# A change to a kernel

A Trainium2 kernel in raw Bass. Each change is traced through the code before it is run; then its result is given, and at the end why.

## The inputs

From the reference program:

~~~python
kernel_name = 'mk_prb_d1_jaxref_r8_6bbae1'
~~~

The reference program's inputs, by name, type and shape:

~~~text
L0_attn_x: float32 [32, 256, 128]
L0_attn_Wq: float32 [128, 128]
L0_attn_Wk: float32 [128, 128]
L0_attn_Wv: float32 [128, 128]
L0_attn_Wo: float32 [128, 128]
L0_ffn_ln1_w: float32 [128]
L0_ffn_ln1_b: float32 [128]
L0_ffn_in_proj_w: float32 [384, 128]
L0_ffn_in_proj_b: float32 [384]
L0_ffn_out_proj_w: float32 [128, 128]
L0_ffn_out_proj_b: float32 [128]
L0_ffn_ln2_w: float32 [128]
L0_ffn_ln2_b: float32 [128]
L0_ffn_router_w: float32 [8, 128]
L0_ffn_w1: float32 [8, 128, 256]
L0_ffn_w2: float32 [8, 256, 128]
~~~

## The kernel

This version passes the check below. Parts that the changes do not touch are left out, as marked.

~~~python
from contextlib import ExitStack
import concourse.bass as bass
from concourse import mybir
F32 = mybir.dt.float32
BF16 = mybir.dt.bfloat16
F16 = mybir.dt.float16
U32 = mybir.dt.uint32
I32 = mybir.dt.int32
ALU = mybir.AluOpType
ACT = mybir.ActivationFunctionType
AX = mybir.AxisListType
P = 128
NB, NS, E = 32, 256, 128
H = 16
D = E // H
EPS = 1e-5
ST = NS // P
FEAT = D + 1
ROWS = 32
TILE_ROWS = P // ROWS
HG = H // TILE_ROWS
HALF = HG // 2
SHIFT = 3 * FEAT
SPARTS = 2
# ... lines 25 to 27 left out
UNIT = 2.0 ** 14
SLOT = 16
# ... lines 30 to 38 stand in the diff
SEQ = 32
GPOS = TILES * QUAD
GROUPS = NS // GPOS
TOK = TILES * P
NE, FF = 8, 256
FC = FF // P
MASKED = -1.0e30
H2_TOP, W1_TOP = 2.0 ** 4, 2.0 ** 14
TOPK = 2
COLS = TOPK * TILES
BLK = 512
SUBS = BLK // P
BLOCKS = TOPK * NB * NS // BLK + NE
CAP = NB * NS + BLK
XROWS = NE * (CAP + BLK)
GATE = 2 * E
ROWW = GATE + 2
# ... lines 56 to 62 stand in the diff
    if not isinstance(b, int):
        return (True,) * 5
    return tuple(0 <= b + d < NB for d in range(-1, 4))
def first_steps(step, before={}):
# ... lines 67 to 80 left out
def leading(b, p, h):
    prev, cur, nxt, prep, norm = present(b)
    if h + LEAD < H:
        return nxt, b + 1, 1 - p, h + LEAD
# ... lines 85 to 92 stand in the diff
    with eng.Fori(0, GROUPS // 2 - 2) as i:
# ... lines 94 to 99 left out
        self.count = 0
    def next(self):
        self.count += 1
        return self.count
def attention_and_experts_kernel(nc, x, Wq, Wk, Wv, Wo, ln1_w, ln1_b, in_w_t, in_b, out_w_t, out_b,
                                 ln2_w, ln2_b, router_t, w1, w2, out):
    ctx = ExitStack()
    with ctx:
        def sb(name, shape, dt=F32):
            return ctx.enter_context(nc.sbuf_tensor(name, shape, dt))
        def sem(name):
            return ctx.enter_context(nc.semaphore(name))
        out_base = nc.dram_tensor("out_base", (NB, NS, E), F32).ap()
        token_rows = nc.dram_tensor("token_rows", (XROWS, ROWW // 2), U32).ap()
        expert_out = nc.dram_tensor("expert_out", (XROWS, E), U32).ap()
        weight_rows = nc.dram_tensor("weight_rows", (NE * P, WROW // 2), U32).ap()
        places = nc.dram_tensor("places", (NS, NB, TOPK), U32).ap()
        bank = [ctx.enter_context(nc.psum_tensor(f"bank{i}", [P, 512], F32)) for i in range(8)]
# ... lines 118 to 120 left out
        misc = bank[6:8]
        quad_scores, seq_bank, head_bank, tail_bank = bank[0:4], bank[4:6], bank[6], bank[7]
        turn_bank, up_bank, down_bank = misc, bank[3:5], bank[0:2]
        ident = sb("ident", [P, P])
# ... lines 125 to 129 left out
        norm = sb("norm", [P, 2])
# ... lines 131 to 140 left out
        wo = sb("wo", [P, E])
        x_in = [sb(f"x_in{p}", [P, ST, E]) for p in range(2)]
# ... lines 143 to 158 stand in the diff
        shift = [sb(f"shift{k}", [P, ST, SPARTS, TILE_ROWS, HALF], F16) for k in range(2)]
        shiftT = [sb(f"shiftT{k}", [SROWS, NS], F16) for k in range(2)]
# ... lines 161 to 164 left out
        oT_all = sb("oT_all", [P, NS])
        z_out = [sb(f"z_out{p}", [P, ST, E]) for p in range(2)]
        in_wT = sb("in_wT", [P, 3 * E])
        in_bT = sb("in_bT", [P, 3])
# ... lines 169 to 180 left out
        causal = sb("causal", [P, H, SEQ], BF16)
        index8 = sb("index8", [P, TILES, NE])
        below = sb("below", [P, P], BF16)
        onesb = sb("onesb", [P, P], BF16)
        xg = [sb(f"xg{p}", [P, TILES, E]) for p in range(2)]
# ... lines 186 to 198 stand in the diff
        gqT = sb("gqT", [P, TOK])
        Kexp = sb("Kexp", [P, GPOS, QUAD, SEQ])
        Vexp = sb("Vexp", [P, TILES, H, QUAD, FEAT])
# ... lines 202 to 208 left out
        x1 = sb("x1", [P, TILES, E])
# ... lines 210 to 216 stand in the diff
        hn2T = sb("hn2T", [P, TOK])
# ... lines 218 to 239 left out
        count = sb("count", [1, NE])
# ... lines 241 to 250 left out
        table = sb("table", [1, 2, BLOCKS], I32)
        ending = sb("ending", [1, NE], I32)
        xrow = [sb(f"xrow{k}", [P, SUBS, ROWW], F16) for k in range(XBUFS)]
# ... lines 254 to 263 stand in the diff
        s_ident = sem("s_ident")
        s_pool = sem("s_pool")
        s_setup = sem("s_setup")
        s_vones = sem("s_vones")
        s_zeroed = sem("s_zeroed")
        s_bvw = sem("s_bvw")
        s_dve = sem("s_dve")
# ... lines 271 to 288 left out
        s_half_ps, s_half = ([sem(f"{n}{k}") for k in range(2)] for n in ("s_half_ps", "s_half"))
        s_shift = [sem(f"s_shift{k}") for k in range(2)]
# ... lines 291 to 303 left out
        s_pr_ps = sem("s_pr_ps")
# ... lines 305 to 311 stand in the diff
        s_masks = sem("s_masks")
# ... lines 313 to 318 left out
        s_gr = sem("s_gr")
# ... lines 320 to 323 left out
        s_gq_ps = sem("s_gq_ps")
        s_gq = sem("s_gq")
# ... lines 326 to 329 left out
        s_sc = sem("s_sc")
# ... lines 331 to 359 left out
        s_table = sem("s_table")
        s_bx = [sem(f"s_bx{k}") for k in range(XBUFS)]
        s_turn_ps = sem("s_turn_ps")
        s_turned = sem("s_turned")
        s_up = sem("s_up")
# ... lines 365 to 371 stand in the diff
            own = Own()
            pool.memset(minus_half[:], -0.5).then_inc(s_pool, 1)
            pool.wait_ge(s_pool, own.next())
            pool.memset(epsilon[:], EPS).then_inc(s_pool, 1)
# ... lines 376 to 392 left out
            def normalise_x(n, p):
# ... lines 394 to 396 left out
                pool.tensor_tensor(rstd[:], mv[:, :, 1], epsilon[:, 0:ST], ALU.add).then_inc(s_pool, 1)
                pool.wait_ge(s_pool, own.next())
                pool.tensor_tensor(rstd[:], rstd[:], minus_half[:, 0:ST], ALU.pow).then_inc(s_pool, 1)
                pool.wait_ge(s_pool, own.next())
                for st in range(ST):
# ... lines 402 to 411 stand in the diff
                pool.tensor_tensor(sq[:].rearrange(flat), eight, eight, ALU.mult).then_inc(s_pool, 1)
                pool.wait_ge(s_pool, own.next())
                pool.tensor_tensor(sq[:, :, :, 0:4], sq[:, :, :, 0:4], sq[:, :, :, 4:8],
                                   ALU.add).then_inc(s_pool, 1)
                pool.wait_ge(s_pool, own.next())
                pool.tensor_tensor(sq[:, :, :, 0:2], sq[:, :, :, 0:2], sq[:, :, :, 2:4],
                                   ALU.add).then_inc(s_pool, 1)
                pool.wait_ge(s_pool, own.next())
                pool.tensor_tensor(sq[:, :, :, 0], sq[:, :, :, 0], sq[:, :, :, 1], ALU.add).then_inc(s_pool, 1)
                pool.wait_ge(s_pool, own.next())
# ... lines 422 to 433 stand in the diff
                var = gmv[:, :, 1]
# ... lines 435 to 464 stand in the diff
            def scatter(n, p, lo, hi):
# ... lines 466 to 471 left out
            def add_x(n, p):
# ... lines 473 to 476 left out
                pool.tensor_tensor(acc[p][:], x1[:], xa[p][:], ALU.add).then_inc(s_acc, 1)
            def low_part(n, p):
                pool.wait_ge(s_hi, n + 1)
# ... lines 480 to 491 stand in the diff
                if late:
# ... lines 493 to 536 stand in the diff
                pool.wait_ge(s_pool, own.next())
# ... lines 538 to 562 left out
                for q in range(QUAD):
                    pool.memset(Vexp[q * SEQ:(q + 1) * SEQ, :, :, q, D:D + 1], 1.0).then_inc(s_vones, 1)
# ... lines 565 to 574 stand in the diff
                return pe.matmul(o, l, r, start=start, stop=stop, skip_group_check=True)
            def half16(m):
                return misc[m][:].bitcast(F16)
# ... lines 578 to 584 left out
            def project_qk(n, p):
# ... lines 586 to 589 left out
                for st in range(ST):
                    ins = mm(out[:, st], xnT[p][:, st * P:(st + 1) * P], wqk[:].rearrange("p a h d -> p a (h d)"))
                ins.then_inc(s_qk_ps, 1)
            def project_v(n, p):
# ... lines 594 to 600 stand in the diff
                    if isinstance(n, int) and n == 0:
                        pe.wait_ge(s_vexp, GROUPS)
                        pe.wait_ge(s_zeroed, 2)
                for a in range(2):
# ... lines 605 to 611 stand in the diff
                return slice(ROWS * (h % TILE_ROWS), ROWS * (h % TILE_ROWS + 1)), h // TILE_ROWS
# ... lines 613 to 657 left out
            def merge_transposes(b):
                pe.wait_ge(s_on, b + 1)
                for st in range(ST):
# ... lines 661 to 672 stand in the diff
                for st in range(ST):
                    ins = pe.transpose(half16(1)[0:SROWS, st * P:(st + 1) * P],
                                       shift[k][:, st].rearrange("p j r g -> p (j r g)"), identh[:])
# ... lines 676 to 744 left out
            def h2_transposes(n):
                pe.wait_ge(s_h2s, n + 1)
                for t in range(TILES):
                    ins = pe.transpose(tail_bank[:, t * P:(t + 1) * P], h2s[:, t, :], ident[:])
                ins.then_inc(s_h2_ps, 1)
            def router_logits(n):
                pe.wait_ge(s_h2, n + 1)
                for t in range(TILES):
                    ins = mm(tail_bank[:, t * NE:(t + 1) * NE], hn2T[:, t * P:(t + 1) * P], router[:])
                ins.then_inc(s_lg_ps, 1)
            def ranks(n):
                pe.wait_ge(s_pick, n + 1)
                mm(tail_bank[:, 0:(COLS + 1) * NE], below[:], pick[:].rearrange("p j e -> p (j e)"), stop=False)
                for j in range(COLS):
                    ins = mm(tail_bank[:, (j + 1) * NE:(COLS + 1) * NE].rearrange("p (j e) -> p j e", e=NE), onesb[:],
# ... lines 760 to 773 stand in the diff
                    ranks(g - 1)
                if isinstance(g, int) and g == -1:
                    expert_setup()
                if head:
                    causal_scores(g + 1)
# ... lines 779 to 786 stand in the diff
# ... lines 787 to 839 left out
            def step(b, p):
                prev, cur, nxt, prep, norm = present(b)
                for h in range(H):
# ... lines 843 to 852 left out
                    if h == PE_AT["half1"] and nxt:
                        if isinstance(b, int) and b < 2:
# ... lines 855 to 861 stand in the diff
                        else:
                            pe.wait_ge(s_z, b - 1)
# ... lines 864 to 866 left out
                    if h == PE_AT["half0"] and prep:
                        if prev:
# ... lines 869 to 879 stand in the diff
# ... lines 880 to 909 left out
        def _(dve):
# ... lines 911 to 957 left out
            def half_out(n, p, k):
                dve.wait_ge(s_half_ps[k], n + 1)
                if positive(H * (n - 2) + 8 * k + 8):
                    dve.wait_ge(s_col, H * (n - 2) + 8 * k + 8)
                dve.tensor_copy(QKT[p][:, :, HALF * k:HALF * (k + 1), :],
                                misc[0][:].bitcast(F16).rearrange("p (a g s) -> p a g s", a=2, g=HALF)
                                ).then_inc(s_half[k], 1)
# ... lines 965 to 972 left out
            def split_shift(n, k):
                dve.wait_ge(s_max, H * n + 8 * k + 8)
                if positive(n):
# ... lines 976 to 986 stand in the diff
                dve.reciprocal(rsum[:], src[:, :, D]).then_inc(s_dve, 1)
                dve.wait_ge(s_dve, own.next())
                if positive(b):
                    dve.wait_ge(s_oa_ps, b)
                dst = o_nat[:].rearrange("p s j d -> p (s j) d")
                dve.tensor_tensor(dst, src[:, :, 0:D], rsum[:].unsqueeze(2).broadcast_to([P, 2 * ST * 8, D]),
                                  ALU.mult).then_inc(s_on, 1)
            def group_statistics(n, p):
                dve.wait_ge(s_xg[p], n * 32 + (64 - 32 * p))
                if positive(n):
                    dve.wait_ge(s_gr, n)
                for t in range(TILES):
                    ins = dve.bn_stats(gstats[:, t, :], xg[p][:, t, :])
                ins.then_inc(s_dve, 1)
                dve.wait_ge(s_dve, own.next())
# ... lines 1002 to 1012 stand in the diff
                    dve.wait_ge(s_sc, 4 * n + r + 1)
# ... lines 1014 to 1026 left out
            def causal_normalise(n):
                for k in range(2):
                    dve.wait_ge(s_spv, 2 * n + k + 1)
                    src = seq_bank[k][:, 0:8 * QUAD * FEAT].rearrange("p (h n c) -> p h n c", h=8, n=QUAD)
                    dve.reciprocal(srec[k][:], src[:, :, :, D]).then_inc(s_dve, 1)
                    dve.wait_ge(s_dve, own.next())
                    if positive(n):
                        dve.wait_ge(s_a_ps, n)
                    for q in range(QUAD):
                        ins = dve.tensor_tensor(so_nat[:, q, 8 * k:8 * k + 8, :], src[:, :, q, 0:D],
                                                srec[k][:, :, q].unsqueeze(2).broadcast_to([P, 8, D]), ALU.mult)
                    ins.then_inc(s_son, 1)
# ... lines 1039 to 1056 left out
            def high_part(n, p):
                dve.wait_ge(s_h2s, n + 1)
                if positive(n * 64 - 64 * p):
                    dve.wait_ge(s_scat[p], n * 64 - 64 * p)
                dve.tensor_copy(rows[p][:, 0, :, 0:E], h2s[:]).then_inc(s_hi, 1)
# ... lines 1062 to 1088 left out
            def make_spots(n, p):
# ... lines 1090 to 1101 left out
                dve.tensor_reduce(spotf[:], spot[:], AX.X, ALU.add).then_inc(s_dve, 1)
                dve.wait_ge(s_dve, own.next())
                if positive(n * 32 - 32 * p):
# ... lines 1105 to 1121 stand in the diff
                if isinstance(g, int) and g == -1:
# ... lines 1123 to 1141 stand in the diff
                for r in range(1, QUAD):
                    dve.tensor_copy(causal[r * SEQ:(r + 1) * SEQ], causal[0:SEQ])
# ... lines 1144 to 1180 left out
            def block_table():
# ... lines 1182 to 1220 left out
                dve.tensor_copy(table[:, 1, :], owner[:]).then_inc(s_table, 1)
            def turn_out(i):
# ... lines 1223 to 1225 left out
                dve.tensor_copy(turned[i % 2][:].rearrange("p a s -> p (a s)"),
# ... lines 1227 to 1236 stand in the diff
                for i in range(BLOCKS):
                    if i + 1 < BLOCKS:
# ... lines 1239 to 1242 left out
            def step(b, p):
                prev, cur, nxt, prep, norm = present(b)
                own.count = 0
                dve.sem_clear(s_dve)
# ... lines 1247 to 1270 stand in the diff
                    dve.wait_ge(s_dve, own.next())
# ... lines 1272 to 1278 stand in the diff
            zero()
# ... lines 1280 to 1285 left out
        def _(act):
# ... lines 1287 to 1328 left out
            def shift_out(n, k):
                act.wait_ge(s_sht_ps[k], n + 1)
                if positive(16 * SHIFT_DMAS * n):
                    act.wait_ge(s_shd[k], 16 * SHIFT_DMAS * n)
                act.copy(shiftT[k][:], misc[1][:].bitcast(F16)[0:SROWS, 0:NS]).then_inc(s_sht[k], 1)
            def hn_out(n):
# ... lines 1335 to 1337 left out
                if positive(n):
# ... lines 1339 to 1344 stand in the diff
                    if isinstance(n, int) and n == 0:
                        act.wait_ge(s_masks, 1)
                    if positive(4 * n):
                        act.wait_ge(s_sc, 4 * n)
# ... lines 1349 to 1364 left out
            def causal_exp(n, r):
# ... lines 1366 to 1368 left out
                act.activation(sprob[:, r], sdiff[:, r], ACT.Exp, scale=float(D) ** -0.5).then_inc(s_sprob, 1)
            def normalise_group(n, p):
                act.wait_ge(s_gr, n + 1)
                act.wait_ge(s_xg[p], n * 32 + (64 - 32 * p))
# ... lines 1373 to 1386 stand in the diff
                if positive(n):
# ... lines 1388 to 1399 left out
            def h2_out(n):
# ... lines 1401 to 1403 left out
                act.activation(hn2T[:], tail_bank[:], ACT.Identity, bias=ln2b[:, 0:1],
                               scale=ln2w_top[:, 0:1]).then_inc(s_h2, 1)
            def router_exp(n):
                act.wait_ge(s_top, n + 1)
                if positive(n):
# ... lines 1409 to 1417 stand in the diff
                    expand_k(g + 1, 0, 2)
                if late:
# ... lines 1420 to 1447 left out
            def step(b, p):
                prev, cur, nxt, prep, norm = present(b)
                for h in range(H):
                    if cur:
                        probabilities(b, h)
                    if h == ACT_AT["copy_out"] and prev:
# ... lines 1454 to 1461 stand in the diff
                        merged_out(b - 1)
                    if h == ACT_AT["output"] and prev:
# ... lines 1464 to 1475 left out
        def _(sp):
# ... lines 1477 to 1480 left out
            def place_shift(n, p, k):
                sp.wait_ge(s_sht[k], n + 1)
# ... lines 1483 to 1496 stand in the diff
            def load_x_group(n, p):
                if positive(n - 1):
                    sp.wait_ge(s_gxb, n - 1)
                for q in range(QUAD):
                    sp.dma_start(xg[p][q * SEQ:(q + 1) * SEQ], token(x, n, q)).then_inc(s_xg[p], 16)
# ... lines 1502 to 1510 left out
            def store_places(n, p):
                sp.wait_ge(s_spot, n + 1)
                with nc.allow_non_contiguous_dma(reason="a token's places, by position"):
                    for q in range(QUAD):
                        for k in range(TOPK):
                            sp.dma_start(places.rearrange("(g t q) b k -> g q k b t", t=TILES, q=QUAD)[n, q, k],
# ... lines 1517 to 1527 stand in the diff
                    sp.dma_start(weight_rows.rearrange("(e p) c -> p e c", p=P), wts[:].bitcast(U32)).then_inc(s_wput, 16)
                if head:
# ... lines 1530 to 1561 left out
            def load_block(i):
                k = i % XBUFS
                if i >= XBUFS:
                    sp.wait_ge(s_y, i - XBUFS + 1)
                at = sp.value_load(table[0:1, 0, i:i + 1], min_val=0, max_val=XROWS - BLK)
                of = sp.value_load(table[0:1, 1, i:i + 1], min_val=0, max_val=(NE - 1) * P)
# ... lines 1568 to 1578 stand in the diff
            def blocks():
# ... lines 1580 to 1584 left out
                sp.wait_ge(s_table, 1)
# ... lines 1586 to 1609 stand in the diff
                sp.wait_ge(s_placed[p], 64 * 2 * GROUPS // 2)
# ... lines 1611 to 1617 stand in the diff
# ... lines 1618 to 1636 left out
~~~

## The check

Each version is built for the chip and then run in the instruction-level simulator with its race detector on. The run must end, and the outputs must be finite and agree with the reference within bounds. A version can fail by a data race, a semaphore race, a deadlock, NaN or inf, wrong values, a read of memory that it has not written, or a refusal by the build. The simulator fills memory that was never written with NaN and refuses most reads of bytes that still belong to an earlier tile.

## Change 1, to the kernel above

~~~diff
--- before.py
+++ after.py
@@ -30,9 +30,9 @@
 BLOCK = SLOT + FEAT
 VCOLS = SLOT + H * BLOCK
 LEAD = 4
-PE_AT = dict(half1=0, out=3, merge=5, half0=8, project=11, v=2, shift0=6, x=9, qk=11, shift1=14)
-DVE_AT = dict(half1=1, statistics=0, out=4, shift0=5, half0=9, shift1=12)
-ACT_AT = dict(copy_out=2, v=3, merged=6, shift0=7, x=10, features=12, output=13, shift1=15)
+PE_AT = dict(half1=0, out=3, merge=6, half0=8, project=11, v=2, shift0=7, x=10, qk=12, shift1=15)
+DVE_AT = dict(half1=0, out=2, shift0=4, half0=7, shift1=12, statistics=14)
+ACT_AT = dict(shift1=0, copy_out=2, v=3, merged=7, shift0=8, x=10, output=12, features=13)
 PE_PV = (5, 9, 13, 1)
 TILES = 4
 QUAD = 4
@@ -56,7 +56,7 @@
 W2_AT = 2 * FF
 BIAS_AT = W2_AT + 2 * FC * E
 WROW = BIAS_AT + 2 * FC
-XBUFS = 3
+XBUFS, YBUFS = 6, 3
 def positive(count):
     return not isinstance(count, int) or count > 0
 def present(b):
@@ -85,8 +85,8 @@
     return prep, b + 2, p, h + LEAD - H
 def group_present(g):
     if not isinstance(g, int):
-        return (True,) * 4
-    return tuple(0 <= g + d < GROUPS for d in (-1, 0, 1, 2))
+        return (True,) * 5
+    return tuple(0 <= g + d < GROUPS for d in range(-1, 4))
 def run_groups(eng, step):
     for g in range(-2, 1):
         step(g, g % 2)
@@ -143,16 +143,16 @@
         stats = sb("stats", [P, ST, 6])
         mv = sb("mv", [P, ST, 2])
         rstd = sb("rstd", [P, ST])
-        minus_half = sb("minus_half", [P, TILES])
+        minus_half = sb("minus_half", [P, 2 * TILES])
         epsilon = sb("epsilon", [P, TILES])
         xn = sb("xn", [P, ST, E])
         xnT = [sb(f"xnT{p}", [P, NS]) for p in range(2)]
         feat = sb("feat", [P, 2, ST * H, FEAT])
         sq = sb("sq", [P, 2, ST * H, D])
-        stack = sb("stack", [P, 2, ST, H, ROWS], F16)
+        stack = [sb(f"stack{p}", [P, 2, ST, H, ROWS], F16) for p in range(2)]
         flat = "p a g k -> p (a g) k"
-        parts = stack[:].rearrange("p a s h k -> p (a s h) k")
-        slots = stack[:, :, :, :, 0:SHIFT].rearrange("p a s h (m k) -> p a (s h) m k", k=FEAT)
+        parts = [t[:].rearrange("p a s h k -> p (a s h) k") for t in stack]
+        slots = [t[:, :, :, :, 0:SHIFT].rearrange("p a s h (m k) -> p a (s h) m k", k=FEAT) for t in stack]
         QKT = [sb(f"QKT{p}", [P, 2, HG, NS], F16) for p in range(2)]
         V = [sb(f"V{p}", [P, ST, VCOLS]) for p in range(2)]
         rowmin = [sb(f"rowmin{k}", [P, ST, TILE_ROWS, HALF]) for k in range(2)]
@@ -186,13 +186,10 @@
         xa = [sb(f"xa{p}", [P, TILES, E]) for p in range(2)]
         gstats = sb("gstats", [P, TILES, 6])
         gmv = sb("gmv", [P, TILES, 2])
-        gr1 = sb("gr1", [P, TILES])
-        gr2 = sb("gr2", [P, TILES])
-        gr12 = sb("gr12", [P, TILES])
+        gr = sb("gr", [P, 2, TILES])
+        gb = sb("gb", [P, 2, TILES])
         gneg = sb("gneg", [P, TILES])
-        gb1 = sb("gb1", [P, TILES])
-        gb12 = sb("gb12", [P, TILES])
-        gt = sb("gt", [P, TILES])
+        gt = sb("gt", [P, 2, TILES])
         gxh = sb("gxh", [P, TILES, E])
         gxb = [sb(f"gxb{p}", [P, TILES, E]) for p in range(2)]
         hnT = sb("hnT", [P, TOK])
@@ -210,7 +207,6 @@
         stats2 = sb("stats2", [P, TILES, 6])
         mv2 = sb("mv2", [P, TILES, 2])
         rstd2 = sb("rstd2", [P, TILES])
-        top_tile = sb("top_tile", [P, TILES])
         spare = sb("spare", [1, 1])
         rbias2 = sb("rbias2", [P, TILES])
         h2s = sb("h2s", [P, TILES, E])
@@ -254,10 +250,10 @@
         wrow = [sb(f"wrow{k}", [P, WROW], F16) for k in range(XBUFS)]
         turned = [sb(f"turned{k}", [P, 2, BLK], F16) for k in range(2)]
         hmid = [[sb(f"hmid{k}_{c}", [P, BLK]) for c in range(FC)] for k in range(2)]
-        y_sb = [sb(f"y{k}", [P, SUBS, E]) for k in range(2)]
+        y_sb = [sb(f"y{k}", [P, SUBS, E]) for k in range(YBUFS)]
         base_t = [sb(f"base_t{p}", [P, ST, E]) for p in range(2)]
         place = [sb(f"place{p}", [P, ST, TOPK], U32) for p in range(2)]
-        ysel = [sb(f"ysel{p}", [P, TOPK, ST, E]) for p in range(2)]
+        ysel = [xa[p][:].rearrange("p (k s) e -> p k s e", k=TOPK) for p in range(2)]
         s_dma_w = sem("s_dma_w")
         s_dma_wo = sem("s_dma_wo")
         s_dma_w2 = sem("s_dma_w2")
@@ -305,7 +301,8 @@
         s_z = sem("s_z")
         s_based = [sem(f"s_based{p}") for p in range(2)]
         s_sel = [sem(f"s_sel{p}") for p in range(2)]
-        s_comb = sem("s_comb")
+        s_placein = [sem(f"s_placein{p}") for p in range(2)]
+        s_ysum = sem("s_ysum")
         s_out = [sem(f"s_out{p}") for p in range(2)]
         s_group = sem("s_group")
         s_dma_w1 = sem("s_dma_w1")
@@ -365,7 +362,7 @@
         s_mid = sem("s_mid")
         s_down = sem("s_down")
         s_y = sem("s_y")
-        s_yd = [sem(f"s_yd{k}") for k in range(2)]
+        s_yd = [sem(f"s_yd{k}") for k in range(YBUFS)]
         block = ctx.enter_context(nc.Block())
         @block.gpsimd
         def _(pool):
@@ -402,10 +399,10 @@
                     ins = pool.tensor_scalar(xn[:, st, :], x_in[p][:, st, :], mv[:, st, 0:1],
                                              rstd[:, st:st + 1], ALU.subtract, ALU.mult)
                 ins.then_inc(s_xn, 1)
-            def features_stack(n):
+            def features_stack(n, p):
                 pool.wait_ge(s_feat, n + 1)
-                if positive(n):
-                    pool.wait_ge(s_half_ps[1], n)
+                if positive(n - 1):
+                    pool.wait_ge(s_half_ps[1], n - 1)
                 if isinstance(n, int) and n == 0:
                     pool.wait_ge(s_zeroed, 1)
                 eight = feat[:].rearrange(flat)[:, :, 0:D]
@@ -422,12 +419,12 @@
                 pool.tensor_scalar(feat[:, :, :, D], sq[:, :, :, 0], var_scale[:, 0:1], None,
                                    ALU.mult).then_inc(s_pool, 1)
                 pool.wait_ge(s_pool, own.next())
-                pool.tensor_copy(parts[:, :, 0:FEAT], feat[:].rearrange(flat)).then_inc(s_pool, 1)
+                pool.tensor_copy(parts[p][:, :, 0:FEAT], feat[:].rearrange(flat)).then_inc(s_pool, 1)
                 pool.wait_ge(s_pool, own.next())
                 for a in range(2):
-                    pool.tensor_copy(slots[:, a, :, 1 + a, :], slots[:, a, :, 0, :])
+                    pool.tensor_copy(slots[p][:, a, :, 1 + a, :], slots[p][:, a, :, 0, :])
                 for a in range(2):
-                    ins = pool.tensor_tensor(slots[:, a, :, 2 - a, :], feat[:, a], slots[:, a, :, 0, :],
+                    ins = pool.tensor_tensor(slots[p][:, a, :, 2 - a, :], feat[:, a], slots[p][:, a, :, 0, :],
                                              ALU.subtract)
                 ins.then_inc(s_stack, 1)
             def scales(n):
@@ -435,30 +432,23 @@
                 pool.wait_ge(s_gvar, n + 1)
                 if positive(n):
                     pool.wait_ge(s_gxb, n)
-                pool.tensor_tensor(gt[:], var, epsilon[:], ALU.add).then_inc(s_pool, 1)
-                pool.wait_ge(s_pool, own.next())
-                pool.tensor_tensor(gr1[:], gt[:], minus_half[:], ALU.pow)
+                pool.tensor_tensor(gt[:, 0], var, epsilon[:], ALU.add)
+                pool.tensor_scalar(gt[:, 1], var, 1.0 + EPS, EPS * EPS, ALU.mult, ALU.add)
                 pool.tensor_scalar(gneg[:], gmv[:, :, 0], -1.0, None, ALU.mult).then_inc(s_pool, 1)
                 pool.wait_ge(s_pool, own.next())
-                pool.tensor_tensor(gt[:], gr1[:], gr1[:], ALU.mult)
-                pool.tensor_tensor(gb1[:], gneg[:], gr1[:], ALU.mult).then_inc(s_pool, 1)
-                pool.wait_ge(s_pool, own.next())
-                pool.tensor_tensor(gt[:], gt[:], var, ALU.mult).then_inc(s_pool, 1)
-                pool.wait_ge(s_pool, own.next())
-                pool.tensor_tensor(gt[:], gt[:], epsilon[:], ALU.add).then_inc(s_pool, 1)
-                pool.wait_ge(s_pool, own.next())
-                pool.tensor_tensor(gr2[:], gt[:], minus_half[:], ALU.pow).then_inc(s_pool, 1)
-                pool.wait_ge(s_pool, own.next())
-                pool.tensor_tensor(gr12[:], gr1[:], gr2[:], ALU.mult)
-                pool.tensor_tensor(gb12[:], gb1[:], gr2[:], ALU.mult).then_inc(s_gr, 1)
+                pool.tensor_tensor(gr[:].rearrange("p a t -> p (a t)"), gt[:].rearrange("p a t -> p (a t)"),
+                                   minus_half[:], ALU.pow).then_inc(s_pool, 1)
+                pool.wait_ge(s_pool, own.next())
+                pool.tensor_tensor(gb[:, 0], gneg[:], gr[:, 0], ALU.mult)
+                pool.tensor_tensor(gb[:, 1], gneg[:], gr[:, 1], ALU.mult).then_inc(s_gr, 1)
             def scales2(n):
                 pool.wait_ge(s_var2, n + 1)
                 if positive(n):
                     pool.wait_ge(s_h2s, n)
                 pool.tensor_tensor(rstd2[:], mv2[:, :, 1], epsilon[:], ALU.add)
-                pool.tensor_tensor(rbias2[:], mv2[:, :, 0], top_tile[:], ALU.mult).then_inc(s_pool, 1)
-                pool.wait_ge(s_pool, own.next())
-                pool.tensor_tensor(rstd2[:], rstd2[:], minus_half[:], ALU.pow).then_inc(s_pool, 1)
+                pool.tensor_scalar(rbias2[:], mv2[:, :, 0], -H2_TOP, None, ALU.mult).then_inc(s_pool, 1)
+                pool.wait_ge(s_pool, own.next())
+                pool.tensor_tensor(rstd2[:], rstd2[:], minus_half[:, 0:TILES], ALU.pow).then_inc(s_pool, 1)
                 pool.wait_ge(s_pool, own.next())
                 pool.tensor_tensor(rbias2[:], rbias2[:], rstd2[:], ALU.mult)
                 pool.tensor_scalar(rstd2[:], rstd2[:], H2_TOP, None, ALU.mult).then_inc(s_rstd2, 1)
@@ -480,12 +470,13 @@
                 pool.tensor_tensor(rows[p][:, 0, :, E:2 * E], h2s[:], rows[p][:, 0, :, 0:E],
                                    ALU.subtract).then_inc(s_lo, 1)
             def group_step(g, p):
-                late, tail, head, norm = group_present(g)
+                late, tail, head, norm, ahead = group_present(g)
                 own.count = 0
                 pool.sem_clear(s_pool)
                 if norm:
                     scales(g + 2)
                 if late:
+                    low_part(g - 1, 1 - p)
                     scatter(g - 1, 1 - p, 0, 3)
                 if tail:
                     scales2(g)
@@ -493,44 +484,45 @@
                     scatter(g - 1, 1 - p, 3, COLS)
                 if tail:
                     add_x(g, p)
-                    low_part(g, p)
                 if isinstance(g, int) and g == -2:
                     masks()
                     attention_scales()
             def gather(n, p):
                 if isinstance(n, int) and n == 0:
-                    for k in range(2):
-                        pool.wait_ge(s_yd[k], 16 * BLOCKS // 2)
-                pool.wait_ge(s_based[p], n * 16 + (32 - 16 * p))
+                    for k in range(YBUFS):
+                        pool.wait_ge(s_yd[k], 16 * ((BLOCKS - k + YBUFS - 1) // YBUFS))
+                pool.wait_ge(s_placein[p], n * 8 + (16 - 8 * p))
                 if positive(n - 1):
-                    pool.wait_ge(s_comb, n - 1)
+                    pool.wait_ge(s_pr_ps, n - 1)
                 pool.tensor_tensor(spare[:], epsilon[0:1, 0:1], epsilon[0:1, 0:1], ALU.add)
                 for k in range(TOPK):
                     for st in range(ST):
                         pool.indirect_dma_start(ysel[p][:, k, st, :].bitcast(U32), None, expert_out,
                                                 bass.IndirectOffsetOnAxis(place[p][:, st, k:k + 1], 0)
                                                 ).then_inc(s_sel[p], 16)
-            def combine(n, p):
-                pool.wait_ge(s_z, n + 1)
+            def add_selected(n, p):
                 pool.wait_ge(s_sel[p], n * 32 + (64 - 32 * p))
-                pool.tensor_tensor(base_t[p][:], base_t[p][:], ysel[p][:, 0], ALU.add).then_inc(s_pool, 1)
-                pool.wait_ge(s_pool, own.next())
-                pool.tensor_tensor(base_t[p][:], base_t[p][:], ysel[p][:, 1], ALU.add).then_inc(s_pool, 1)
-                pool.wait_ge(s_pool, own.next())
-                pool.tensor_tensor(z_out[p][:], z_out[p][:], base_t[p][:], ALU.add).then_inc(s_comb, 1)
+                pool.tensor_tensor(ysel[p][:, 0], ysel[p][:, 0], ysel[p][:, 1], ALU.add).then_inc(s_ysum, 1)
+            def store_blocks():
+                pool.wait_ge(s_table, 1)
+                for i in range(BLOCKS):
+                    at = pool.value_load(table[0:1, 0, i:i + 1], min_val=0, max_val=XROWS - BLK)
+                    pool.wait_ge(s_y, i + 1)
+                    pool.dma_start(expert_out[bass.ds(at, BLK), :].rearrange("(s p) e -> p s e", p=P),
+                                   y_sb[i % YBUFS][:].bitcast(U32)).then_inc(s_yd[i % YBUFS], 16)
             def step(b, p):
                 prev, cur, nxt, prep, norm = present(b)
                 own.count = 0
                 pool.sem_clear(s_pool)
                 if norm:
                     normalise_x(b + 3, 1 - p)
-                    features_stack(b + 3)
-                if not (isinstance(b, int) and not 0 <= b - 2 < NB):
-                    combine(b - 2, p)
                 if cur:
                     gather(b, p)
+                if norm:
+                    features_stack(b + 3, 1 - p)
+                if cur:
+                    add_selected(b, p)
             def masks():
-                pool.memset(top_tile[:], -H2_TOP)
                 pool.memset(onesb[:], 1.0)
                 pool.memset(below[:], 1.0)
                 pool.memset(head_mask[:], 1.0).then_inc(s_pool, 1)
@@ -565,10 +557,8 @@
                     pool.wait_ge(s_vones, q + 1)
             run_groups(pool, group_step)
             first_steps(step)
+            store_blocks()
             rest_steps(pool, step)
-            own.count = 0
-            pool.sem_clear(s_pool)
-            combine(NB - 1, (NB - 1) % 2)
         @block.tensor
         def _(pe):
             def mm(o, l, r, start=True, stop=True):
@@ -594,7 +584,7 @@
                 for st in range(ST):
                     ins = mm(misc[1][:, st * P:(st + 1) * P], xnT[p][:, st * P:(st + 1) * P], wv[:])
                 ins.then_inc(s_v_ps, 1)
-            def stack_transposes(n, k):
+            def stack_transposes(n, p, k):
                 m = half16(0).rearrange("p (a g s t) -> p a g s t", a=2, g=HALF, s=ST)
                 if k == 0:
                     pe.wait_ge(s_stack, n + 1)
@@ -605,7 +595,7 @@
                     for g in range(HALF):
                         for st in range(ST):
                             h = TILE_ROWS * (HALF * k + g)
-                            ins = pe.transpose(m[:, a, g, st], stack[:, a, st, h:h + TILE_ROWS, :].rearrange(
+                            ins = pe.transpose(m[:, a, g, st], stack[p][:, a, st, h:h + TILE_ROWS, :].rearrange(
                                 "p h k -> p (h k)"), identh[:])
                 ins.then_inc(s_half_ps[k], 1)
             def head_rows(h):
@@ -661,12 +651,17 @@
                     ins = pe.transpose(misc[0][:, st * P:(st + 1) * P],
                                        o_nat[:, st].rearrange("p h d -> p (h d)"), ident[:])
                 ins.then_inc(s_oa_ps, 1)
-            def project_out(b):
+            def project_out(b, p):
                 if isinstance(b, int) and b == 0:
                     pe.wait_ge(s_dma_wo, 16 * H)
                 pe.wait_ge(s_oa, b + 1)
+                pe.wait_ge(s_ysum, b + 1)
+                pe.wait_ge(s_based[p], b * 8 + (16 - 8 * p))
                 for st in range(ST):
-                    ins = mm(misc[0][:, st * P:(st + 1) * P], oT_all[:, st * P:(st + 1) * P], wo[:])
+                    to = misc[0][:, st * P:(st + 1) * P]
+                    mm(to, oT_all[:, st * P:(st + 1) * P], wo[:], stop=False)
+                    mm(to, ident[:], base_t[p][:, st], start=False, stop=False)
+                    ins = mm(to, ident[:], ysel[p][:, 0, st], start=False)
                 ins.then_inc(s_pr_ps, 1)
             def shift_transposes(n, k):
                 pe.wait_ge(s_shift[k], n + 1)
@@ -760,14 +755,19 @@
                              pick[:, j:j + 1, :].broadcast_to([P, COLS - j, NE]), start=False, stop=(j == COLS - 1))
                 ins.then_inc(s_rank, 1)
             def group_step(g, p):
-                late, tail, head, norm = group_present(g)
+                late, tail, head, norm, ahead = group_present(g)
                 if head:
                     hn_transposes(g + 1)
+                if tail:
+                    keep_warm(3)
+                if head:
                     causal_q(g + 1)
                 if late:
-                    router_logits(g - 1)
+                    h2_transposes(g - 1)
                 if head:
                     causal_k(g + 1)
+                if late:
+                    router_logits(g - 1)
                 if tail:
                     causal_pv(g)
                 if late:
@@ -779,8 +779,12 @@
                     causal_v(g + 1)
                 if tail:
                     merged_transposes(g)
+                    keep_warm(2)
                     causal_out(g)
-                    h2_transposes(g)
+                    keep_warm(16)
+            def keep_warm(times):
+                for i in range(times):
+                    mm(seq_bank[0][:], onesb[:], causal[:].rearrange("k h t -> k (h t)"))
             def expert_setup():
                 pe.wait_ge(s_centred, 1)
                 mm(tail_bank[:, 0:2 * E], ones[:], wqk_sq[:]).then_inc(s_norm_ps, 1)
@@ -855,7 +859,7 @@
                             pe.wait_ge(s_half[0], b + 2)
                         else:
                             pe.wait_ge(s_z, b - 1)
-                        stack_transposes(b + 1, 1)
+                        stack_transposes(b + 1, 1 - p, 1)
                     if h == PE_AT["out"] and prev:
                         if nxt:
                             pe.wait_ge(s_half[1], b + 2)
@@ -869,11 +873,11 @@
                             pe.wait_ge(s_oa, b)
                         elif nxt:
                             pe.wait_ge(s_half[1], b + 2)
-                        stack_transposes(b + 2, 0)
+                        stack_transposes(b + 2, p, 0)
                     if h == PE_AT["project"] and prev:
                         if prep:
                             pe.wait_ge(s_half[0], b + 3)
-                        project_out(b - 1)
+                        project_out(b - 1, 1 - p)
                     if h == PE_AT["v"] and nxt:
                         if cur:
                             pe.wait_ge(s_sht[1], b + 1)
@@ -976,11 +980,10 @@
                     dve.wait_ge(s_sht_ps[k], n)
                 dve.tensor_scalar(shift[k][:, :, 0], rowmin[k][:], 1.0 / UNIT, None, ALU.mult).then_inc(s_dve, 1)
                 dve.wait_ge(s_dve, own.next())
-                for st in range(ST):
-                    ins = dve.scalar_tensor_tensor(out=shift[k][:, st, 1], in0=rowmin[k][:, st],
-                                                   scalar=1.0 / UNIT, in1=shift[k][:, st, 0],
-                                                   op0=ALU.mult, op1=ALU.subtract)
-                ins.then_inc(s_shift[k], 1)
+                dve.scalar_tensor_tensor(out=shift[k][:, :, 1].rearrange("p s r g -> p s (r g)"),
+                                         in0=rowmin[k][:].rearrange("p s r g -> p s (r g)"), scalar=1.0 / UNIT,
+                                         in1=shift[k][:, :, 0].rearrange("p s r g -> p s (r g)"),
+                                         op0=ALU.mult, op1=ALU.subtract).then_inc(s_shift[k], 1)
             def normalise_out(b):
                 dve.wait_ge(s_on_ps, b + 1)
                 src = misc[0][:].rearrange("p (g c) -> p g c", c=SLOT)
@@ -1002,11 +1005,6 @@
                 for t in range(TILES):
                     ins = dve.bn_aggr(gmv[:, t, :], gstats[:, t, :])
                 ins.then_inc(s_gvar, 1)
-            def take_q(n):
-                dve.wait_ge(s_gq_ps, n + 1)
-                if positive(4 * n):
-                    dve.wait_ge(s_sc, 4 * n)
-                dve.tensor_scalar(gqT[:], head_bank[:], in_bT[:, 0:1], None, ALU.add).then_inc(s_gq, 1)
             def score_maxima(n, lo, hi):
                 for r in range(lo, hi):
                     ps = quad_scores[r][:].rearrange("p (h t) -> p h t", h=H)
@@ -1105,17 +1103,17 @@
                     dve.wait_ge(s_placed[p], n * 64 - 64 * p)
                 dve.tensor_copy(spots[p][:], spotf[:]).then_inc(s_spot, 1)
             def group_step(g, p):
-                late, tail, head, norm = group_present(g)
+                late, tail, head, norm, ahead = group_present(g)
                 own.count = 0
                 dve.sem_clear(s_dve)
                 if tail:
                     block_transposes(g)
-                if head:
-                    take_q(g + 1)
+                if late:
+                    high_part(g - 1, 1 - p)
+                if norm:
+                    group_statistics(g + 2, p)
                 if late:
                     choose(g - 1)
-                if norm:
-                    group_statistics(g + 2, p)
                 if isinstance(g, int) and g == -2:
                     group_setup()
                     attention_setup()
@@ -1123,19 +1121,17 @@
                     attention_norms()
                     expert_weights()
                     attention_scales()
+                if tail:
+                    causal_normalise(g)
                 if late:
                     second_rows(g - 1, 1 - p)
                     make_spots(g - 1, 1 - p)
-                if tail:
-                    causal_normalise(g)
                 if head:
                     score_maxima(g + 1, 0, 2)
                 if tail:
                     make_x1(g, p)
                 if head:
                     score_maxima(g + 1, 2, 4)
-                if tail:
-                    high_part(g, p)
             def group_setup():
                 dve.wait_ge(s_group, 16 * 8)
                 dve.wait_ge(s_ident, 3)
@@ -1227,10 +1223,10 @@
                                 turn_bank[i % 2][:].bitcast(F16)).then_inc(s_turned, 1)
             def expert_y(i):
                 dve.wait_ge(s_down, i + 1)
-                if i >= 2:
-                    dve.wait_ge(s_yd[i % 2], 16 * (i // 2))
+                if i >= YBUFS:
+                    dve.wait_ge(s_yd[i % YBUFS], 16 * (i // YBUFS))
                 gates = xrow[i % XBUFS][:, :, GATE:GATE + 2].bitcast(F32)
-                dve.tensor_tensor(y_sb[i % 2][:], down_bank[i % 2][:].rearrange("p (s e) -> p s e", s=SUBS),
+                dve.tensor_tensor(y_sb[i % YBUFS][:], down_bank[i % 2][:].rearrange("p (s e) -> p s e", s=SUBS),
                                   gates.broadcast_to([P, SUBS, E]), ALU.mult).then_inc(s_y, 1)
             def blocks():
                 turn_out(0)
@@ -1247,24 +1243,26 @@
                 for h in range(H):
                     if h == DVE_AT["half1"] and nxt:
                         half_out(b + 1, 1 - p, 1)
+                    if h == DVE_AT["out"] and prev:
+                        normalise_out(b - 1)
+                    if h == DVE_AT["half0"] and prep:
+                        half_out(b + 2, p, 0)
                     rows, n, q, i = leading(b, p, h)
                     if rows:
                         take_max(n, i)
                     if h == DVE_AT["statistics"] and norm:
                         x_statistics(b + 3, 1 - p)
-                    if h == DVE_AT["out"] and prev:
-                        normalise_out(b - 1)
                     if h == DVE_AT["shift0"] and nxt:
                         split_shift(b + 1, 0)
-                    if h == DVE_AT["half0"] and prep:
-                        half_out(b + 2, p, 0)
                     if h == DVE_AT["shift1"] and nxt:
                         split_shift(b + 1, 1)
             def zero():
                 own.count = 0
                 dve.sem_clear(s_dve)
                 dve.memset(xrow[XBUFS - 1][:], 0.0).then_inc(s_blank, 1)
-                dve.memzero(stack[:]).then_inc(s_dve, 1)
+                for t in stack:
+                    ins = dve.memzero(t[:])
+                ins.then_inc(s_dve, 1)
                 dve.wait_ge(s_dve, own.next())
                 for t in V:
                     dve.memset(t[:], 0.0).then_inc(s_dve, 1)
@@ -1272,7 +1270,9 @@
                     ins = dve.memset(t[:, :, SLOT:].rearrange("p s (h k) -> p s h k", k=BLOCK)[:, :, :, D], 1.0)
                     ins.then_inc(s_dve, 1)
                     dve.wait_ge(s_dve, own.next())
-                dve.memset(stack[:, 1, :, :, SHIFT:SHIFT + SPARTS], UNIT).then_inc(s_zeroed, 1)
+                for t in stack:
+                    ins = dve.memset(t[:, 1, :, :, SHIFT:SHIFT + SPARTS], UNIT)
+                ins.then_inc(s_zeroed, 1)
                 dve.wait_ge(s_zeroed, 1)
             def clear_pv():
                 dve.memset(pv_bank[:], 0.0).then_inc(s_zeroed, 1)
@@ -1339,6 +1339,11 @@
                     act.wait_ge(s_gv_ps, n)
                 act.activation(hnT[:], head_bank[:], ACT.Identity, bias=ln1b[:, 0:1],
                                scale=ln1w[:, 0:1]).then_inc(s_hn, 1)
+            def take_q(n):
+                act.wait_ge(s_gq_ps, n + 1)
+                if positive(4 * n):
+                    act.wait_ge(s_sc, 4 * n)
+                act.activation(gqT[:], head_bank[:], ACT.Identity, bias=in_bT[:, 0:1]).then_inc(s_gq, 1)
             def expand_k(n, lo, hi):
                 if lo == 0:
                     act.wait_ge(s_gk_ps, n + 1)
@@ -1373,14 +1378,14 @@
                 if positive(n):
                     act.wait_ge(s_hn_ps, n)
                 for t in range(TILES):
-                    ins = act.activation(gxh[:, t, :], xg[p][:, t, :], ACT.Identity, bias=gb12[:, t:t + 1],
-                                         scale=gr12[:, t:t + 1])
+                    ins = act.activation(gxh[:, t, :], xg[p][:, t, :], ACT.Identity, bias=gb[:, 1, t:t + 1],
+                                         scale=gr[:, 1, t:t + 1])
                 ins.then_inc(s_gxh, 1)
                 if positive(n - 1):
                     act.wait_ge(s_xattn, n - 1)
                 for t in range(TILES):
-                    ins = act.activation(gxb[p][:, t, :], xg[p][:, t, :], ACT.Identity, bias=gb1[:, t:t + 1],
-                                         scale=gr1[:, t:t + 1])
+                    ins = act.activation(gxb[p][:, t, :], xg[p][:, t, :], ACT.Identity, bias=gb[:, 0, t:t + 1],
+                                         scale=gr[:, 0, t:t + 1])
                 ins.then_inc(s_gxb, 1)
             def merged_rows(n):
                 act.wait_ge(s_a_ps, n + 1)
@@ -1409,9 +1414,10 @@
                     act.wait_ge(s_spot, n)
                 act.activation(lexp[:], ldiff[:], ACT.Exp).then_inc(s_le, 1)
             def group_step(g, p):
-                late, tail, head, norm = group_present(g)
+                late, tail, head, norm, ahead = group_present(g)
                 if head:
                     hn_out(g + 1)
+                    take_q(g + 1)
                 if late:
                     h2_out(g - 1)
                 if head:
@@ -1454,8 +1460,8 @@
                         copy_out(b - 1)
                     if h == ACT_AT["features"] and norm:
                         features(b + 3)
-                    if h == ACT_AT["shift1"] and nxt:
-                        shift_out(b + 1, 1)
+                    if h == ACT_AT["shift1"] and cur:
+                        shift_out(b, 1)
                     if h == ACT_AT["v"] and nxt:
                         v_out(b + 1, 1 - p)
                     if h == ACT_AT["merged"] and prev:
@@ -1483,14 +1489,17 @@
                 for j in range(SPARTS):
                     sp.dma_start(QKT[p][SHIFT + j:P:ROWS, 0, HALF * k:HALF * (k + 1), :],
                                  shiftT[k][j * TILE_ROWS * HALF:(j + 1) * TILE_ROWS * HALF, :]).then_inc(s_shd[k], 16)
+            def load_place(b, p):
+                if positive(b - 1):
+                    sp.wait_ge(s_sel[p], b * 32 - 32 * p)
+                with nc.allow_non_contiguous_dma(reason="two places of a token"):
+                    sp.dma_start(place[p][:], places[:, b, :].rearrange("(s p) k -> p s k", p=P)).then_inc(s_placein[p], 16)
             def load_base(b, p):
                 if positive(b - 1):
-                    sp.wait_ge(s_comb, b - 1)
-                with nc.allow_non_contiguous_dma(reason="two places of a token"):
-                    sp.dma_start(place[p][:], places[:, b, :].rearrange("(s p) k -> p s k", p=P)).then_inc(s_based[p], 16)
+                    sp.wait_ge(s_pr_ps, b - 1)
                 sp.dma_start(base_t[p][:], out_base[b].rearrange("(s p) e -> p s e", p=P)).then_inc(s_based[p], 16)
             def store_out(b, p):
-                sp.wait_ge(s_comb, b + 1)
+                sp.wait_ge(s_z, b + 1)
                 sp.dma_start(out[b].rearrange("(s p) e -> p s e", p=P), z_out[p][:]).then_inc(s_out[p], 16)
             def token(a, n, q):
                 return a.rearrange("b (g t q) e -> g q b t e", t=TILES, q=QUAD)[n, q]
@@ -1517,11 +1526,12 @@
                                          spots[p][q * SEQ:(q + 1) * SEQ, k * TILES:(k + 1) * TILES]
                                          ).then_inc(s_placed[p], 16)
             def group_step(g, p):
-                late, tail, head, norm = group_present(g)
-                if norm:
-                    load_x_group(g + 2, p)
+                late, tail, head, norm, ahead = group_present(g)
                 if isinstance(g, int) and g == -2:
+                    load_x_group(0, 0)
                     load_weights()
+                if ahead:
+                    load_x_group(g + 3, 1 - p)
                 if isinstance(g, int) and g == 0:
                     sp.wait_ge(s_setup, 2)
                     sp.wait_ge(s_dma_w2, 16 * FC)
@@ -1568,11 +1578,6 @@
                 sp.dma_start(xrow[k][:].bitcast(U32), token_rows[bass.ds(at, BLK), :].rearrange("(s p) c -> p s c", p=P)
                              ).then_inc(s_bx[k], 16)
                 sp.dma_start(wrow[k][:].bitcast(U32), weight_rows[bass.ds(of, P), :]).then_inc(s_bx[k], 16)
-            def store_block(i):
-                sp.wait_ge(s_y, i + 1)
-                at = sp.value_load(table[0:1, 0, i:i + 1], min_val=0, max_val=XROWS - BLK)
-                sp.dma_start(expert_out[bass.ds(at, BLK), :].rearrange("(s p) e -> p s e", p=P),
-                             y_sb[i % 2][:].bitcast(U32)).then_inc(s_yd[i % 2], 16)
             def pad(at):
                 sp.dma_start(token_rows[at, :].rearrange("(s p) c -> p s c", p=P),
                              xrow[XBUFS - 1][:].bitcast(U32)).then_inc(s_padded, 16)
@@ -1586,24 +1591,22 @@
                 sp.wait_ge(s_wput, 16)
                 for p in range(2):
                     sp.wait_ge(s_scat[p], 16 * COLS * GROUPS // 2)
-                for i in range(XBUFS - 1):
+                for i in range(BLOCKS):
                     load_block(i)
-                for i in range(BLOCKS):
-                    if i + XBUFS - 1 < BLOCKS:
-                        load_block(i + XBUFS - 1)
-                    store_block(i)
             def step(b, p):
                 prev, cur, nxt, prep, norm = present(b)
+                if cur:
+                    place_shift(b, p, 1)
+                if nxt:
+                    load_place(b + 1, 1 - p)
+                if cur:
+                    load_base(b, p)
                 if norm and not (isinstance(b, int) and b + 4 >= NB):
                     load_x(b + 4, p)
                 if nxt:
                     place_shift(b + 1, 1 - p, 0)
-                if not (isinstance(b, int) and not 0 <= b - 2 < NB):
-                    store_out(b - 2, p)
-                if nxt:
-                    place_shift(b + 1, 1 - p, 1)
-                if cur:
-                    load_base(b, p)
+                if prev:
+                    store_out(b - 1, 1 - p)
             run_groups(sp, group_step)
             for p in range(2):
                 sp.wait_ge(s_accd[p], 64 * GROUPS // 2)
@@ -1611,7 +1614,6 @@
             first_steps(step)
             blocks()
             rest_steps(sp, step)
-            store_out(NB - 1, (NB - 1) % 2)
             for p in range(2):
                 sp.wait_ge(s_out[p], 16 * NB // 2)
 _INS = ['L0_attn_x', 'L0_attn_Wq', 'L0_attn_Wk', 'L0_attn_Wv', 'L0_attn_Wo', 'L0_ffn_ln1_w', 'L0_ffn_ln1_b',
~~~

### Trace

1. Hunks in order.
- `PE_AT`, `DVE_AT`, `ACT_AT`: new head positions; ACT's shift1 becomes 0.
- `XBUFS` 3 to 6 and `YBUFS` 3: `xrow`, `wrow`, `y_sb`, `s_bx`, `s_yd`.
- `group_present`: a fifth flag. Group tensors: `gr`, `gb`, `gt` become [P,2,TILES], `minus_half` [P,8]; `top_tile` goes.
- `stack` doubled by parity. `ysel` becomes a view of `xa`. `s_comb` goes; `s_placein` and `s_ysum` arrive.
- Pool: new `scales`, `low_part` one group later, `combine` gone, `add_selected` and `store_blocks` new.
- PE: `h2_transposes` one step later, `keep_warm` on `seq_bank[0]`, `project_out` with three matmuls per `st`.
- DVE: one `scalar_tensor_tensor`, new group order, `half_out`/`normalise_out` ahead of `take_max`, `expert_y` on three slots.
- ACT: `take_q`, `shift_out(b, 1)` one step later. SP: `load_place`, split base load, group loads three ahead, stores moved.

2. Space: `xrow` 4*258*2 = 2064 B and `wrow` 1028*2 = 2056 B, three more of each = 12360 B; one more `y_sb` 2048; one more `stack` 4096; `ysel` gives back 4096. Growth is about 14.1 KiB per partition. Hidden tensors prevent a total.

3. Scales arithmetic. Old `gr12` is (var+e)^-.5 * (var/(var+e)+e)^-.5 = (var(1+e)+e*e)^-.5, which is `gr[:, 1]`. `gb[:, 1]` = `gneg` times it, as before. The pow has [P,8] on each operand, and `minus_half` is written over all 8. Rewriting `gr` follows `pool.wait_ge(s_gxb, n)`, after ACT's last read. Two `s_pool` increments meet two waits. `normalise_x` takes `minus_half[:, 0:ST]`, still legal.

4. Group loads. `step(g, g % 2)` from -2: group 0 into `xg[0]`, then `ahead` puts group 1 into `xg[1]`. At g=-1 group 2 goes to `xg[0]` after `s_gxb` 1. With GROUPS=16 the loop covers g=1..12, so g+3 is at most 15: no overrun. Thresholds for `s_xg[0]` are 64, 128; each load adds 64.

5. Can the group order lock? At step g, DVE does `high_part(g-1)`, statistics, `choose(g-1)`, then `causal_normalise(g)`. PE does `h2_transposes(g-1)`, `causal_k`, `router_logits(g-1)`, `causal_pv(g)`. ACT does `hn_out`, `take_q(g+1)`, `h2_out(g-1)`. `choose` needs the logits, which need `s_h2`, which needs the transposes; `take_q` needs `causal_q`, issued earlier. Pool's `low_part(g-1)` needs `s_hi`, near the front of DVE's step. The visible chain is acyclic.

6. `keep_warm`: operands are bf16 `onesb` [P,128] and `causal` [P,512], output one fp32 bank (bank 4). At g=0 it follows `hn_transposes(1)`, which needs group 1's normalised rows; those come through `s_gr`, after Pool's `masks`, and `s_gvar` of group 1, after DVE's `group_setup`. Both operands exist. Could it overwrite a live `seq_bank[0]`? DVE reads it in `causal_normalise(g)` and signals `s_son`; the later calls come after `merged_transposes(g)`, whose waits are hidden but which consumes `so_nat`. The calls at the start of step g precede `causal_pv(g)`. Whether a hidden line uses the bank otherwise cannot be told.

7. `stack` parity: `features_stack(b+3, 1-p)` at b=-3 has p=1, so n=0 uses `stack[0]`; `stack_transposes(b+2, p, 0)` at b=-2 uses p=0, and `(b+1, 1-p, 1)` at b=-1 uses 0. Agreement. Reuse for n=2 waits `s_half_ps[1]` >= 1, the last transposes of n=0. Zeroing and the UNIT columns cover both.

8. `project_out`: `start=True` on the first matmul of each `st`, then two with `start=False`. The Trainium skill says `first_mm` clears bits of the whole bank; the `st`=0 group is already complete when `st`=1 starts, so no open sum is lost. `ident` times a tile reproduces it. `s_based[p]` at b=0 is 16, b=1 is 16, b=2 is 32: one load per batch. `load_base` reuse waits `s_pr_ps` b-1, so `project_out(b-2)` has read it.

9. `gather`: `s_placein` 16 at n=0 and 1. Reuse of `ysel[p]` waits `s_pr_ps` n-1, past `add_selected(n-2)` too. `load_place(b)` waits `s_sel[p]` at b*32-32p: b=2 gives 64, all four gathers of n=0. `xa` in the groups is last read by `add_x`; SP waits `s_accd` before the blocks, and `gather(0)` waits every block's `s_yd`. Slot counts are 14, 13, 13, sum 40 = BLOCKS.

10. `store_blocks` on Pool: it waits `s_table` before `value_load`. `expert_y(3)` waits `s_yd[0]` 16, the store of block 0. `load_block(6)` waits `s_y` 1, after block 0's gates and weights are consumed. Pool reaches it only after `first_steps`, which `features_stack` no longer holds back by a batch. If `first_steps` included b=0, `gather(0)` would stop on `s_yd`; its range is left out.

11. Positions. PE out 3 with DVE out 2, PE half0 8 with DVE half0 7: DVE has taken maxima through h=1 and h=6 when it waits. A two-deep score buffer lets PE arrive; that depth is hidden. `split_shift(b+1, 1)` at h=12 needs the last maximum of b+1, taken at h=11. Correct.

12. `shift_out(b, 1)` at h=0 of step b reads `misc[1]`, written at PE h=15 of step b-1. The next `misc[1]` writer is `project_v` at h=2, behind `pe.wait_ge(s_sht[1], b + 1)`. SP's `place_shift(b, p, 1)` opens step b; heads 8 up of batch b come at h=8. In the steady state it closes.

13. The expert phase also owns `misc` as `turn_bank`. Does it fall between shift transposes of batch 0 (step -1) and `shift_out(0, 1)` (step 0)? If `first_steps` ends at b=-1, block 1's transposes would hit bank 7 before ACT reads it, and SP no longer waits `s_sht[1]` before `load_block`. If it ends at b=-2, step -1 follows the blocks and the hazard vanishes. The range is left out, so this is undecided.

14. `split_shift` operands: "p s (r g)" views on both sides are [P,2,32/2-style] equal shapes. `take_q` on ACT reads `head_bank` with a [P,1] bias; legal. `store_out(b-1)` waits `s_z` b, the only writer of `z_out` now.

15. Weighing: every visible count, parity and operand closes. The riskiest new access is the delayed `shift_out(b, 1)` read of bank 7, closed in the loop by `pe.wait_ge(s_sht[1], b + 1)`, open only at the unseen edge between `first_steps` and the blocks. A data race there is the leading alternative. Forecast: a pass, with modest confidence.

Verdict before the run: it passes the check (chance of passing: 60 in 100).

### Result

The version deadlocked.

~~~text
DeadlockException: Deadlock detected!
simulate(): machine quiescent with 37 timeline(s) still parked — deadlock:
  core 0 I-2863: parked on SemWait { wait: SyncWait { sync_type: semaphore, id: 121, ant_name: Some("s_xn"), wait_mode: sem_ge_imm, wait_value: Some(2), wait_reg: None }, receive_overhead_ns: 29 }
  core 0 I-488: parked on SemWait { wait: SyncWait { sync_type: semaphore, id: 120, ant_name: Some("s_var"), wait_mode: sem_ge_imm, wait_value: Some(2), wait_reg: None }, receive_overhead_ns: 8 }
  core 0 I-6927: parked on SemWait { wait: SyncWait { sync_type: semaphore, id: 144, ant_name: Some("s_row"), wait_mode: sem_ge_imm, wait_value: Some(1), wait_reg: None }, receive_overhead_ns: 7 }
~~~

## Trying a fix

The printed part of the cut message shows `s_xn` parked at 2, `s_var` at 2 and `s_row` at 1. By the printed call sites these are likely the PE transposes of batch 1, Pool in `normalise_x(1, ...)`, and DVE in `take_max(0, 0)`. At b = -2, `leading` first yields rows at h = 12, for batch 0. DVE stops there for a score that PE issues only after its head 10. PE's "x" work at head 10 needs `xn` of batch 1; Pool needs its statistics; and DVE computes those at head 14, behind the blocked maximum. Setting `statistics=14` closed that cycle, and it would recur in every step. The statistics of b + 3 must come well before PE's head 10. DVE's position supplies that: moving the PE transposes later would push them past `qk=12` and `features=13`, which consume them in the same step.

~~~diff
--- before.py
+++ after.py
@@ -32,5 +32,5 @@
 LEAD = 4
 PE_AT = dict(half1=0, out=3, merge=6, half0=8, project=11, v=2, shift0=7, x=10, qk=12, shift1=15)
-DVE_AT = dict(half1=0, out=2, shift0=4, half0=7, shift1=12, statistics=14)
+DVE_AT = dict(half1=0, out=2, shift0=4, half0=7, shift1=12, statistics=0)
 ACT_AT = dict(shift1=0, copy_out=2, v=3, merged=7, shift0=8, x=10, output=12, features=13)
 PE_PV = (5, 9, 13, 1)
~~~

With `statistics=0`, DVE has waited for no leading score beyond head 0 of the step, so Pool can normalise batch b + 3 before PE reaches head 10. The loads and buffer parities stay as they were and no space is added. The remaining risk is what the deadlock hid: the delayed `shift_out(0, 1)` read of bank 7 around the expert blocks, and the new ordering of `half_out` and `take_max`. A pass is somewhat more likely than not. Chance of passing: 62 in 100.

The patched version failed with a data race.

~~~text
RaceCondition: Single-core race (core 0)
WRITE(spare) without proper synchronization with prior op WRITE(spare) which is Pool instruction #1062, but this WRITE is only synchronized with Pool instructions through #1061.
Prior Instruction I-1491 :  PL TensorTensor wait:S[s_pr_ps]>=28 out=[dt.float32@spare_set:[[1, 1], [1, 1]]] in=[dt.float32@epsilon_set:[[4, 1], [1, 1]], dt.float32@epsilon_set:[[4, 1], [1, 1]]] op=AluOpType.add 
Current Instruction I-1509 :  PL TensorTensor wait:S[s_pr_ps]>=29 out=[dt.float32@spare_set:[[1, 1], [1, 1]]] in=[dt.float32@epsilon_set:[[4, 1], [1, 1]], dt.float32@epsilon_set:[[4, 1], [1, 1]]] op=AluOpType.add 
~~~

### A second try, on top of the first

The first fault is gone, since the run reaches the last batches; a race it hid now shows. `I-1491` waits `s_pr_ps` at 28, so it is the `spare` write of `gather(29)`; `I-1509` waits 29 and belongs to `gather(30)`. Up to batch 28, `features_stack` follows `gather` and its `s_pool` waits cover that write. From 29, `norm` is false and `combine`, with its own waits, is gone. `s_pr_ps` at 29 means `project_out(28)`, reached through `s_ysum` of `add_selected(28)`, which precedes write #1062; hence order only through #1061. Batches 30 and 31 repeat the gap. Dropping `combine` set it off. The write needs its own completion awaited before the next: an increment and wait on `s_pool` in `gather` gives that in every step, whatever `norm` is.

~~~diff
--- before.py
+++ after.py
@@ -495,5 +495,6 @@
                 if positive(n - 1):
                     pool.wait_ge(s_pr_ps, n - 1)
-                pool.tensor_tensor(spare[:], epsilon[0:1, 0:1], epsilon[0:1, 0:1], ALU.add)
+                pool.tensor_tensor(spare[:], epsilon[0:1, 0:1], epsilon[0:1, 0:1], ALU.add).then_inc(s_pool, 1)
+                pool.wait_ge(s_pool, own.next())
                 for k in range(TOPK):
                     for st in range(ST):
~~~

Each step clears `s_pool` and resets `own.count`, and every earlier increment of the step has been awaited, so the new pair stays in count with and without `norm`. The next `spare` write then follows a wait on this one. No space is added, and Pool waits only for its own instruction. What remains is a fault in the last two batches or the drain, where hidden branches of PE and ACT decide the bank order; the steps already run make a pass likely. Chance of passing: 80 in 100.

The patched version passed the check.

The run confirms the second patch, and with it that `statistics=0` leaves no cycle behind; the patched version was not run on a chip. The patch cures the reported race by real order, not by silencing. Pool now waits for the `spare` write before it issues the gathers. The first try's "it would recur in every step" is false: step -3 has no rows, and from b=29 `norm` is false. Its reading of PE's transposes and of `s_row` rests on left-out lines.

## Why change 1 failed

The rule behind the deadlock is not written in the code. The Trainium skill's architecture page gives each engine its own instruction stream, and a stream that stands at a wait issues nothing behind it. The earlier kernel was protected by `statistics=0`. A chip would hang too: the skill's page on hangs lists an unsatisfiable set of semaphore waits.

The second fault is one of order within Pool. The Trainium skill's GPSIMD page says that consecutive Pool instructions are no barrier between Q7 cores; completion gates only what waits on the semaphore. A wait on another engine's count covers no more Pool work than that count was built on. The earlier kernel was protected by the waits in `combine`. Both writes of `spare` store the same sum at partition 0, which is one Q7 core's share, so this pair is not the page's hazard between two cores and threatens no output value. The patch adds the completion wait that the race detector asks for; no wrong result on a chip is shown without it.

The trace in hindsight. Step 11 went wrong. Under "Positions" it tested `out`, `half0` and `shift1`, but never `statistics=14`, the largest move in `DVE_AT`. It also let "A two-deep score buffer lets PE arrive" carry the order between PE and DVE, which speaks only of PE running ahead, not of PE held at `x=10`.

The printed lines were enough to suspect the cycle, although the bodies of `take_max` and of PE's x transposes are left out: `normalise_x` reads `mv`, `x=10` places the transposes, and `take_max(n, i)` precedes `x_statistics` in DVE's loop.

Step 9 followed `place` and `ysel` through `gather` but passed over the `spare` write. The hunks of `gather`, `combine` and Pool's `step` print what was needed: with `norm` false, Pool's step has no `s_pool` wait left.

Step 15 weighed only "every visible count, parity and operand"; its choice of the delayed `shift_out(b, 1)` as the riskiest access and its forecast of a pass were wrong. Step 14's "[P,2,32/2-style]" shape is also wrong: with `TILE_ROWS` 4 and `HALF` 2 the view is [P,2,8], equal on both sides. Step 13's possible race on bank 7 was left undecided; the patched version keeps those lines unchanged and the check accepts them.

To carry over. When a schedule table moves a producer to a later slot in one engine's loop, compare its slot with every consumer's slot on the other engines, and list the waits the moved work now stands behind, starting with the prologue step where they first become active. When a function is removed, look in the last steps too for writes that only its waits had ordered.
